# A change to a kernel

A Trainium2 kernel in raw Bass. Each change is traced through the code before it is run; then its result is given, and at the end why.

## The inputs

From the reference program:

~~~python
kernel_name = 'mk_decoder_preln_d1_seqx_r2_042e71'
~~~

The reference program's inputs, by name, type and shape:

~~~text
x: float32 [2, 2048, 512]
ctx_1024: float32 [2, 77, 512]
mask_BxS2_bk0: bool [2, 77]
L0_attn_Wq: float32 [512, 512]
L0_attn_bq: float32 [512]
L0_attn_Wk: float32 [512, 512]
L0_attn_bk: float32 [512]
L0_attn_Wv: float32 [512, 512]
L0_attn_bv: float32 [512]
L0_xattn_Wq: float32 [512, 32]
L0_xattn_bq: float32 [32]
L0_xattn_Wk: float32 [512, 32]
L0_xattn_bk: float32 [32]
L0_xattn_Wv: float32 [512, 32]
L0_xattn_bv: float32 [32]
L0_xattn_Wout: float32 [512, 512]
L0_xattn_bout: float32 [512]
L0_ffn_Wg: float32 [8, 512]
L0_ffn_W1: float32 [8, 512, 2048]
L0_ffn_W2: float32 [8, 1024, 512]
~~~

## The kernel

This version passes the check below. Parts that the changes do not touch are left out, as marked.

~~~python
from contextlib import ExitStack
import concourse.bass as bass
from concourse import mybir
F32 = mybir.dt.float32
F32R = mybir.dt.float32r
BF16 = mybir.dt.bfloat16
U32 = mybir.dt.uint32
I32 = mybir.dt.int32
U8 = mybir.dt.uint8
ALU = mybir.AluOpType
ACT = mybir.ActivationFunctionType
AX = mybir.AxisListType
P = 128
D = 512
KC = D // P
NB, S = 2, 2048
N = NB * S
GT = 512
NG = S // GT
TI = GT // P
# ... lines 21 to 24 left out
CK, XH = 77, 32
PADW = 96
EX, TOPK, INNER = 8, 2, 1024
CAP = int(N * TOPK * 1.25 / EX)
ET = CAP // P
FJ = INNER // P
W1P, W2P = FJ, FJ // 2
# ... lines 32 to 43 stand in the diff
    table = nc.dram_tensor("slot_table", (TABLE, 2), U32, kind="Internal").ap()
    base = 16512
    front_at, ffn_at, keep_at = [0], [0], [0]
    def place(name, shape, dt, cursor):
        size = 2 if dt == BF16 else 1 if dt == U8 else 4
        for n in shape[1:]:
            size *= n
        t = nc.alloc_sbuf_tensor_at(name, list(shape), dt, offset=base + cursor[0])
        cursor[0] += (size + 31) // 32 * 32
        return t
    def keep(name, shape, dt=F32):
        return place(name, shape, dt, keep_at)
    ident = keep("ident", [P, P])
    tri = keep("tri", [P, P], BF16)
    onesb = keep("onesb", [P, P], BF16)
# ... lines 59 to 66 left out
    wqk = keep("wqk", [P, KC, NB * PADW])
    wgp = keep("wgp", [P, KC, PADW])
    sbias = keep("sbias", [P, NB, CK])
    maskf = keep("maskf", [P, NB, CK])
    kv = keep("kv", [P, PAIRS, PW])
    half_neg = keep("half_neg", [P, TI])
# ... lines 73 to 75 left out
    iota8i = keep("iota8i", [P, EX], I32)
    tok = keep("tok", [P, TI, TOPK])
    toki = keep("toki", [P, TI, TOPK], I32)
# ... lines 79 to 88 stand in the diff
    den = keep("den", [P, 2, 2, 4])
    zz = keep("zz", [P, 2, 2, 4])
    smax = keep("smax", [P, TI])
    ssum = keep("ssum", [P, TI])
    sinv = keep("sinv", [P, TI])
    lg = keep("lg", [P, TI, EX])
    top = keep("top", [P, TI, EX])
    topi = keep("topi", [P, TI, EX], U32)
    gd = keep("gd", [P, TI])
    ge = keep("ge", [P, TI])
# ... lines 99 to 102 left out
    hot = keep("hot", [P, TI, EX], BF16)
    pos = keep("pos", [P, TI, EX])
# ... lines 105 to 121 left out
    def fr(name, shape, dt=F32):
        return place(name, shape, dt, front_at)
    wq_hi, wq_lo, wk_hi, wk_lo = (fr(n, [P, KC, D], F32R) for n in ("wq_hi", "wq_lo", "wk_hi", "wk_lo"))
    x_in = fr("x_in", [P, TI, D])
    xn = fr("xn", [P, TI, D])
# ... lines 127 to 142 left out
    xr = [fr(f"xr{i}", [P, TI, D]) for i in range(2)]
    xn2 = xn
    xn3 = fr("xn3", [P, TI, D])
    vp = fr("vp", [CK, NB * D])
    sc = fr("sc", [P, TI, CK])
    sT_at = front_at[0]
    sT = fr("sT", [CK, TI * P])
# ... lines 150 to 155 left out
    xT2 = alias("xT2", [P, KC, GT], F32, k_at)
    xT3 = alias("xT3", [P, KC, GT], F32, k_at + 8192)
# ... lines 158 to 174 left out
    def ff(name, shape, dt=F32):
# ... lines 176 to 189 left out
    assert base + ffn_at[0] <= nc.sbuf_usable_end, ffn_at
    with ExitStack() as ctx:
        pg = ctx.enter_context(nc.psum_tensor("pg", [P, 4, 512], F32))
        pt = [ctx.enter_context(nc.psum_tensor(f"pt{i}", [P, 512], F32)) for i in range(2)]
        pj = [ctx.enter_context(nc.psum_tensor(f"pj{i}", [P, 512], F32)) for i in range(2)]
        def sem(name):
            return ctx.enter_context(nc.semaphore(name))
# ... lines 197 to 202 left out
        s_xset = sem("xattn_psum_ready")
        s_xev = sem("xattn_copied")
        s_vpev = sem("vp_copied")
# ... lines 206 to 212 stand in the diff
        s_t = sem("xT_psum_ready")
        s_thi = sem("xT_hi_ready")
        s_tlo = sem("xT_lo_ready")
# ... lines 216 to 231 left out
        s_oev = sem("attn_scaled")
        s_xn2 = sem("xn2_ready")
        s_bt = sem("B_transposes_ready")
        s_btev = sem("B_transposes_copied")
        s_s = sem("scores_psum_ready")
        s_sev = sem("scores_copied")
# ... lines 238 to 240 left out
        s_e = sem("score_exp_ready")
        s_x2p = sem("xattn_out_psum_ready")
        s_x2t = sem("x2_tile_ready")
        s_xn3 = sem("xn3_ready")
        s_lgp = sem("logits_psum_ready")
        s_lgev = sem("logits_copied")
        s_gd = sem("gate_diff_ready")
        s_ge = sem("gate_exp_ready")
        s_hot = sem("onehot_ready")
        s_pos = sem("positions_psum_ready")
        s_posev = sem("positions_copied")
        s_dest = sem("slots_ready")
        s_scat = sem("slots_written")
        s_st = sem("x2_x3_stored")
# ... lines 255 to 282 left out
        def wait_alone(engine, semaphore, value):
            engine.to_reg(value)
            engine.wait_ge(s_const, 2)
            engine.wait_ge(semaphore, value)
        @block.sync
        def _(sp):
            for dst, src in ((wk_raw[:], wk.rearrange("(k p) n -> p k n", p=P)),
                             (wq_raw[:], wq.rearrange("(k p) n -> p k n", p=P))):
                sp.dma_start(dst, src).then_inc(s_setup_in, 16)
            sp.dma_start(x_in[:], x_g[0, 0]).then_inc(s_xin, 16)
            for dst, src in ((wv_sb[:], wv.rearrange("(k p) n -> p k n", p=P)),
# ... lines 294 to 299 left out
                sp.dma_start(dst, src).then_inc(s_setup_in, 16)
            sp.wait_ge(s_const, 1)
            sp.dma_start(table_t, tabinit[:].bitcast(U32)).then_inc(s_init, 16)
            sp.dma_start(x3d[N:N + P, :], zrow[:]).then_inc(s_init, 16)
            sp.dma_start(out[N:N + P, :], zrow[:]).then_inc(s_init, 16)
            sp.wait_ge(s_vpev, NB)
            sp.wait_ge(s_xev, 3)
            sp.wait_ge(s_init, 48)
            with sp.Fori(0, NB) as b:
                x_b = batch_of(x_g, b)
                out_b, x3_b = batch_of(out_g, b), batch_of(x3_g, b)
                for g in range(1, NG):
                    sp.wait_ge(s_xn, b * NG + g)
                    sp.dma_start(x_in[:], x_b[g]).then_inc(s_xin, 16)
                for g in range(2):
                    sp.dma_start(xr[g][:], x_b[g]).then_inc(s_xr, 16)
                    wait_alone(sp, s_xr, b * 16 * NG + 16 * (g + 1))
                wait_alone(sp, s_xn, b * NG + NG)
                with sp.If(b < NB - 1):
                    sp.dma_start(x_in[:], x_g[NB - 1, 0]).then_inc(s_xin, 16)
# ... lines 320 to 326 stand in the diff
                        sp.dma_start(xr[g % 2][:], x_b[g + 2]).then_inc(s_xr, 16)
            def piece(e, s):
                if s < W1P:
                    return w1[e, s]
                return w2[e].rearrange("(q f p) n -> q p f n", q=W2P, p=P)[s - W1P]
            def dst(s):
                t = stage[s % STG]
                return t[:] if s < W1P else t[:].rearrange("p (f n) -> p f n", f=2)
            sp.wait_ge(s_kv, NB)
            for s in range(WP):
                if s == STG:
                    sp.wait_ge(s_meta, 1)
                    sp.dma_start(etab_next[:], table_t[:, 0:ET]).then_inc(s_etab, 16)
                if s >= STG:
                    sp.wait_ge(s_w_lo, s - STG + 1)
                sp.dma_start(dst(s), piece(0, s)).then_inc(s_wst[s % STG], 16)
            with sp.Fori(1, EX) as e:
                sp.wait_ge(s_etc, e)
                sp.dma_start(etab_next[:], table_t[:, bass.ds(e * ET, ET)]).then_inc(s_etab, 16)
                for s in range(WP):
                    sp.wait_ge(s_w_lo, e * WP + s - STG + 1)
                    if s < W1P:
                        src = w1[bass.ds(e, 1), s].rearrange("o p n -> (o p) n")
                    else:
                        src = w2[bass.ds(e, 1)].rearrange("o (q f p) n -> (o q) p f n",
                                                          q=W2P, p=P)[s - W1P]
                    sp.dma_start(dst(s), src).then_inc(s_wst[s % STG], 16)
            sp.wait_ge(s_etc, EX)
            sp.dma_start(etab_next[:], table_t[:, EX * ET:(EX + 1) * ET]).then_inc(s_etab, 16)
            tiles = sp.value_load(meta[0:1, 1, EX:EX + 1], min_val=0, max_val=EX * ET)
            wait_alone(sp, s_add, 16 * tiles)
        @block.gpsimd
        def _(pool):
# ... lines 360 to 371 left out
            step(p.memset(onesb[:], 1.0))
            step(p.affine_select(out=tri[:], in_=onesb[:], compare_op=ALU.is_gt, fill=0.0, base=0,
# ... lines 374 to 376 left out
            p.memset(wqk[:], 0.0)
            p.memset(wgp[:], 0.0)
            p.memset(half_neg[:], -0.5)
            p.memset(half_pos[:], 0.5)
            p.memset(minus1[:], -1.0)
            p.memset(carry[:], 0.0)
# ... lines 383 to 389 left out
            with pool.Fori(0, NB) as b:
                n[0] = 0
                def link(ins):
                    n[0] += 1
# ... lines 394 to 404 stand in the diff
                        if g == 0 and i == 0:
                            ins = p.tensor_copy(k_sum[:], kf[i % 2][:])
                        else:
                            wait_alone(pool, s_ks, b * NG * TI + g * TI + i)
                            ins = p.tensor_tensor(k_sum[:], k_sum[:], kf[i % 2][:], ALU.add)
                        ins.then_inc(s_ks, 1)
                def sigma(g):
                    wait_alone(pool, s_s2, b * NG + g + 1)
                    link(p.tensor_scalar(sig[:, :, 0], mv2[:, :, 1], CK / (CK - 1.0), None, ALU.mult))
                    link(p.tensor_tensor(sig[:, :, 1], sig[:, :, 0], half_pos[:], ALU.pow))
                    link(p.tensor_scalar(sig[:, :, 2], sig[:, :, 1], SIG_EPS, None, ALU.add))
                    p.tensor_tensor(sig[:, :, 3], sig[:, :, 2], minus1[:], ALU.pow).then_inc(s_sig, 1)
                def scatter(g):
                    wait_alone(pool, s_dest, b * NG + g + 1)
                    for c in range(TI * TOPK):
                        p.indirect_dma_start(
                            out=table, out_offset=bass.IndirectOffsetOnAxis(ap=dest[:, c:c + 1], axis=0),
                            in_=pack[:, c, :], in_offset=None).then_inc(s_scat, 16)
                rsqrt_var()
                for g in range(NG):
# ... lines 425 to 439 stand in the diff
                    p.indirect_dma_start(
                        out=xg[:, i, :], out_offset=None, in_=x3d,
                        in_offset=bass.IndirectOffsetOnAxis(ap=src_tab[:, t0 + i, 0:1], axis=0)
# ... lines 443 to 446 left out
            with pool.Fori(0, EX) as e:
                count = pool.value_load(meta[0:1, 0, bass.ds(e, 1)], min_val=0, max_val=CAP)
                tb = pool.value_load(meta[0:1, 1, bass.ds(e, 1)], min_val=0, max_val=EX * ET)
# ... lines 450 to 453 left out
                def ahead(c, tiles, from_next):
                    wait_alone(pool, s_xet, tb + 4 * c + CHUNKS[c])
                    if from_next:
                        wait_alone(pool, s_etab, 16 * (e + 2))
                        gather(etab_next, 0, tiles)
                    else:
                        gather(etab, 4 * (c + 1), tiles)
                def add_rows(c):
                    for i in range(CHUNKS[c]):
# ... lines 463 to 465 left out
                        p.indirect_dma_start(
                            out=out, out_offset=bass.IndirectOffsetOnAxis(ap=etab[:, t, 0:1], axis=0),
                            in_=ost[i % 2][:], in_offset=None, compute_op=ALU.add).then_inc(s_add, 16)
# ... lines 469 to 483 left out
        def _(act):
            a = nc.scalar
            act.wait_ge(s_setup_in, 16 * SETUP_LOADS)
            a.activation(wk_hi[:], wk_raw[:], ACT.Copy).then_inc(s_whi, 1)
            a.activation(wq_hi[:], wq_raw[:], ACT.Copy).then_inc(s_whi, 1)
            act.wait_ge(s_const, 2)
            a.activation(ones_r[:], ones[0:1, :], ACT.Copy)
            a.activation(bk_hi[:], bk_row[:], ACT.Copy).then_inc(s_whi, 1)
            for b in range(NB):
                act.wait_ge(s_xset, 3 + b)
                a.activation(vp[:, b * D:(b + 1) * D], pg[0:CK, b, :], ACT.Copy).then_inc(s_vpev, 1)
            with act.Fori(0, NB) as b:
                JG = 2 * TI
                def turned_hi(g):
                    for k in range(KC):
                        act.wait_ge(s_t, b * NG * KC + g * KC + k + 1)
                        a.activation(xT_hi[:, k, :], pt[k % 2][:], ACT.Copy).then_inc(s_thi, 1)
                def job(g, j):
# ... lines 502 to 505 left out
                    bias = 0.0 if j < TI else bq_c[:, j - TI:j - TI + 1]
                    a.activation(fe[j % 2][:], pj[j % 2][:], ACT.Exp, bias=bias)
                    a.activation(frl[j % 2][:], pj[j % 2][:], ACT.Relu, bias=bias).then_inc(s_feat, 1)
                def khi(g, i):
                    act.wait_ge(s_fm, b * NG * JG + g * JG + i + 1)
                    a.activation(k_hi[:, i, :], kf[i % 2][:], ACT.Copy).then_inc(s_khi, 1)
                for g in range(NG):
                    turned_hi(g)
                    act.wait_ge(s_xn, b * NG + g + 1)
                    if g:
                        act.wait_ge(s_g, b * NG + g)
                    a.activation(xn_hi[:], xn[:], ACT.Copy).then_inc(s_xnhi, 1)
# ... lines 518 to 521 left out
                act.wait_ge(s_g, (b + 1) * NG)
                for c in range(2):
                    a.activation(gT[:, c, :], pg[:, c, :], ACT.Copy)
# ... lines 525 to 552 stand in the diff
                        w2_hi[:, 2 * (s - W1P):2 * (s - W1P) + 2].rearrange("p f n -> p (f n)"))
            def split(e, s, final=None):
                act.wait_ge(s_wst[s % STG], e * (16 * WP // STG) + 16 * (s // STG + 1))
                if final is not None:
                    act.wait_ge(s_h, final * FJ + s + 1)
                a.activation(w_dst(s), stage[s % STG][:], ACT.Copy).then_inc(s_w_hi, 1)
            def evac_x(first, tiles):
                for i in tiles:
                    act.wait_ge(s_xet, first + i + 1)
                    a.activation(xe_hi[:, :, i * P:(i + 1) * P],
                                 pt[i % 2][:].rearrange("p (k t) -> p k t", k=KC), ACT.Copy).then_inc(s_xehi, 1)
# ... lines 564 to 566 left out
            with act.Fori(0, EX) as e:
                count = act.value_load(meta[0:1, 0, bass.ds(e, 1)], min_val=0, max_val=CAP)
                tb = act.value_load(meta[0:1, 1, bass.ds(e, 1)], min_val=0, max_val=EX * ET)
                ib = act.value_load(meta[0:1, 2, bass.ds(e, 1)], min_val=0, max_val=EX * 3)
                def jobs(c):
                    w = CHUNKS[c] * P
                    act.wait_ge(s_y, tb + 4 * c)
                    for j in range(FJ + 1):
                        if j < FJ:
# ... lines 576 to 578 left out
                            a.activation(gl[j % 2][:, 0:w], pg[:, j % 2, 0:w], ACT.Gelu).then_inc(s_gl, 1)
                        if j >= 1:
                            act.wait_ge(s_hp, (ib + c) * FJ + j)
                            a.activation(hg_hi[:, j - 1, 0:w], hp[(j - 1) % 2][:, 0:w],
                                         ACT.Copy).then_inc(s_hghi, 1)
                        if c == 0 and 2 <= j < 2 + W2P:
                            split(e, W1P + j - 2)
                def outs(c, last, ahead):
                    per = W1P // CHUNKS[c]
                    following = tb + 4 * c + CHUNKS[c]
                    for i in range(CHUNKS[c]):
# ... lines 590 to 602 left out
                        a.activation(ost[i % 2][:], pj[i % 2][:], ACT.Copy,
                                     scale=etab[:, t, 1:2].bitcast(F32)).then_inc(s_yev, 1)
# ... lines 605 to 617 left out
        def _(pe):
# ... lines 619 to 622 left out
            mm = nc.tensor.matmul
# ... lines 624 to 634 left out
            mm(pt[1][:, NB * CK:2 * NB * CK], bq_b[:], kT[:], start=True, stop=True).then_inc(s_xset, 1)
            for b in range(NB):
                for r in range(KC):
                    mm(pg[0:CK, b, :], vT[:, b * CK:(b + 1) * CK], wout_sb[:, r, :], start=r == 0, stop=False)
                mm(pg[0:CK, b, :], ones[0:1, 0:CK], bout_sb[:], start=False, stop=True).then_inc(s_xset, 1)
# ... lines 640 to 643 left out
            with pe.Fori(0, NB) as b:
                JG = 2 * TI
                def turn(g):
                    pe.wait_ge(s_xn, b * NG + g + 1)
# ... lines 648 to 675 left out
                def gram(g):
                    pe.wait_ge(s_xnlo, b * NG + g + 1)
                    for i in range(TI):
                        pe.wait_ge(s_klo, b * NG * TI + g * TI + i + 1)
                        for c in range(KC):
                            m = slice(c * P, (c + 1) * P)
                            ins = three(pg[:, c, :], xn_hi[:, i, m], xn_lo[:, i, m], k_hi[:, i, :], k_lo[:, i, :],
# ... lines 683 to 692 left out
                mm(pj[0][0:1, :], ones[:, 0:1], k_sum[:], start=True, stop=True).then_inc(s_krow, 1)
                pe.wait_ge(s_krev, b + 1)
                for m in range(KC):
                    mm(pj[1][:, m:m + 1], ksum_row[0:1, m * P:(m + 1) * P], ones[0:1, 0:1], start=True, stop=True)
                pe.wait_ge(s_gev, b + 1)
                for m in range(KC):
                    cols = slice(m * P, (m + 1) * P)
                    for c in range(KC):
                        mm(pt[0][:, cols], gT[:, c, cols], wv_sb[:, c, cols], start=c == 0, stop=False)
# ... lines 702 to 707 stand in the diff
                            pe.wait_ge(s_oev, n - 1)
                        for q in range(PAIRS):
                            ins = mm(pg[:, 2 * (i % 2) + q // 2, (q % 2) * PW:(q % 2 + 1) * PW],
# ... lines 711 to 788 stand in the diff
                for i in tiles:
                    if i >= 2:
                        pe.wait_ge(s_xelo, first + i - 1)
                    for k in range(KC):
                        ins = nc.tensor.transpose(pt[i % 2][:, k * P:(k + 1) * P], xg[:, i, k * P:(k + 1) * P], ident[:])
                    ins.then_inc(s_xet, 1)
            turn_rows(0, range(CHUNKS[0]), CHUNKS[0])
            with pe.Fori(0, EX) as e:
                count = pe.value_load(meta[0:1, 0, bass.ds(e, 1)], min_val=0, max_val=CAP)
                tb = pe.value_load(meta[0:1, 1, bass.ds(e, 1)], min_val=0, max_val=EX * ET)
                ib = pe.value_load(meta[0:1, 2, bass.ds(e, 1)], min_val=0, max_val=EX * 3)
                def up(c, tiles):
                    w = tiles * P
                    pe.wait_ge(s_xelo, tb + 4 * c + CHUNKS[c])
                    for j in range(FJ):
# ... lines 804 to 807 left out
                        for half in range(2):
                            m = slice(half * P, (half + 1) * P)
                            for k in range(KC):
                                ins = three(pg[:, 2 * half + j % 2, 0:w], w1_hi[:, j, k, m], w1_lo[:, j, k, m],
# ... lines 812 to 853 left out
        def _(dve):
# ... lines 855 to 870 left out
            v.tensor_scalar(vT[:], pj[1][:, 0:NB * CK], xbv_sb[:], None, ALU.add).then_inc(s_xev, 1)
# ... lines 872 to 875 left out
            for m in range(KC):
                v.tensor_copy(wqk[:, m, :].rearrange("p (b c) -> p b c", b=NB)[:, :, 0:CK],
                              pt[m // 3][:, m % 3 * NB * CK:(m % 3 + 1) * NB * CK]
                              .rearrange("p (b c) -> p b c", b=NB))
            v.tensor_copy(sbias[:], pt[1][:, NB * CK:2 * NB * CK].rearrange("p (b c) -> p b c", b=NB)
                          ).then_inc(s_xev, 1)
            v.tensor_scalar(maskf[:].rearrange("p b c -> p (b c)"), mask_sb[:], -1e-32, None, ALU.mult)
# ... lines 883 to 885 left out
            v.tensor_copy(wgp[:, :, 0:EX], wg_sb[:]).then_inc(s_xev, 1)
            dve.wait_ge(s_xev, 3)
            with dve.Fori(0, NB) as b:
                n[0] = 0
                ns = [0]
                JG = 2 * TI
                def link(ins, alone=False):
# ... lines 893 to 914 stand in the diff
                        dve.wait_ge(s_thi, b * NG * KC + g * KC + k + 1)
                        low(xT_lo[:, k, :], pt[k % 2][:], xT_hi[:, k, :]).then_inc(s_tlo, 1)
                def job(g, j):
                    m = b * NG * JG + g * JG + j
                    dve.wait_ge(s_feat, m + 1)
                    if j < TI:
# ... lines 921 to 923 left out
                        dst = kf[j % 2][:]
                    else:
                        dst = qT[:, j - TI, g * GT:(g + 1) * GT]
                    v.scalar_tensor_tensor(dst, fe[j % 2][:], 1.0, frl[j % 2][:], ALU.min, ALU.add
# ... lines 928 to 934 stand in the diff
                    low(xn_lo[:], xn[:], xn_hi[:]).then_inc(s_xnlo, 1)
                    for j in range(JG):
                        job(g, j)
# ... lines 938 to 941 left out
                        if g + 1 < NG:
                            if j == 0:
                                stats_in(g + 1, range(2))
                            if j == 1:
                                link(stats_in(g + 1, range(2, TI)))
# ... lines 947 to 953 stand in the diff
                ins.then_inc(s_gev, 1)
                dve.wait_ge(s_kv, b + 1)
                kvp = pt[0][:].rearrange("p (q c) -> p q c", q=PAIRS)
                v.tensor_copy(kv[0:HD, :, 0:HD], kvp[0:HD, :, 0:HD])
                v.tensor_copy(kv[HD:P, :, HW:HW + HD], kvp[HD:P, :, HD:P])
                v.tensor_copy(kv[0:HD, :, HD], pj[1][0:HD, 0:PAIRS])
                v.tensor_copy(kv[HD:P, :, HW + HD], pj[1][HD:P, 0:PAIRS]).then_inc(s_kvev, 1)
                def attention_out(g):
                    x1 = xr[g % 2]
                    dve.wait_ge(s_xr, 16 * (b * NG + g + 1))
                    for pair in range(TI // 2):
                        for q in range(2):
                            dve.wait_ge(s_o, b * NG * TI + g * TI + 2 * pair + q + 1)
                            ins = v.tensor_scalar(den[:, q], pg[:, 2 * q:2 * q + 2, HD:HD + 3 * HW + 1:HW],
                                                  Z_EPS, None, ALU.add)
                        link(ins)
                        for q in range(2):
                            ins = v.reciprocal(zz[:, q], den[:, q])
                        link(ins)
                        for q in range(2):
                            v.tensor_tensor(
                                fe[q][:].rearrange("p (a h c) -> p a h c", a=2, h=4),
                                pg[:, 2 * q:2 * q + 2, 0:4 * HW].rearrange("p a (h w) -> p a h w", w=HW)[:, :, :, 0:HD],
                                zz[:, q].unsqueeze(3).broadcast_to([P, 2, 4, HD]), ALU.mult).then_inc(s_oev, 1)
                        dve.wait_ge(s_oev, b * NG * TI + g * TI + 2 * pair + 2)
                        for q in range(2):
                            i = 2 * pair + q
# ... lines 981 to 993 stand in the diff
                        ins = v.bn_stats(st2[:, i, :], sc[:, i, :])
                    link(ins, True)
# ... lines 996 to 1001 stand in the diff
                                              ALU.subtract, ALU.mult)
                    link(ins)
                    link(v.tensor_tensor(sc[:], sc[:], maskf[:, bass.ds(b, 1), :].broadcast_to([P, TI, CK]), ALU.add))
                    link(v.tensor_reduce(smax[:], sc[:], AX.X, ALU.max))
                    v.tensor_tensor(sc[:], sc[:], smax[:].unsqueeze(2).broadcast_to([P, TI, CK]),
# ... lines 1007 to 1032 stand in the diff
                        ins = v.max(top[:, i, :], lg[:, i, :])
                    link(ins, True)
                    for i in range(TI):
                        ins = v.max_index(topi[:, i, :], top[:, i, :], lg[:, i, :])
                    v.tensor_tensor(gd[:], top[:, :, 1], top[:, :, 0], ALU.subtract).then_inc(s_gd, 1)
                    dve.wait_ge(s_gd, b * NG + g + 1)
                    link(v.tensor_copy(ef[:], topi[:, :, 0:TOPK]))
                    link(v.tensor_tensor(oh[:].rearrange("p i k e -> p (i k) e"),
# ... lines 1041 to 1055 stand in the diff
                    link(v.tensor_scalar(kept[:], pe_[:], float(CAP), None, ALU.is_lt))
                    link(v.tensor_tensor(slot[:], slot[:], trash[:], ALU.subtract))
                    link(v.tensor_tensor(slot[:], slot[:], kept[:], ALU.mult))
                    dve.wait_ge(s_scat, 16 * TI * TOPK * (b * NG + g))
                    v.tensor_tensor(dest[:], slot[:].rearrange("p i k -> p (i k)"),
                                    trash[:].rearrange("p i k -> p (i k)"), ALU.add)
                    v.tensor_copy(pack[:, :, 0], tok[:].rearrange("p i k -> p (i k)"))
                    v.tensor_copy(pack[:].bitcast(F32)[:, :, 1],
                                  gate[:].rearrange("p i k -> p (i k)")).then_inc(s_dest, 1)
# ... lines 1065 to 1080 stand in the diff
            n[0] = 0
            step(v.tensor_scalar(cnt[:], carry[0:1, :], float(CAP), None, ALU.min))
            v.tensor_copy(metaf[:, 0, 0:EX], cnt[:])
            v.tensor_scalar(more[:, 0, :], cnt[:], float(CHUNKS[0] * P), None, ALU.is_gt)
            step(v.tensor_scalar(more[:, 1, :], cnt[:], float((CHUNKS[0] + CHUNKS[1]) * P), None, ALU.is_gt))
            v.scalar_tensor_tensor(need_i[:], more[:, 0, :], 1.0, more[:, 1, :], ALU.add, ALU.add)
            step(v.tensor_scalar(need_t[:], more[:, 0, :], float(CHUNKS[1]), float(CHUNKS[0]), ALU.mult, ALU.add))
            step(v.scalar_tensor_tensor(need_t[:], more[:, 1, :], float(CHUNKS[2]), need_t[:], ALU.mult, ALU.add))
            v.tensor_tensor_scan(metaf[:, 1, 1:EX + 1], need_t[:], zero8[:], 0.0, ALU.add, ALU.add)
            step(v.tensor_tensor_scan(metaf[:, 2, 1:EX + 1], need_i[:], zero8[:], 0.0, ALU.add, ALU.add))
# ... lines 1091 to 1101 left out
            def evac_x(first, tiles):
# ... lines 1103 to 1109 left out
            with dve.Fori(0, EX) as e:
# ... lines 1111 to 1113 left out
                def jobs(c):
                    w = CHUNKS[c] * P
                    for j in range(FJ + 1):
                        if j < FJ:
                            dve.wait_ge(s_gl, (ib + c) * FJ + j + 1)
                            dve.wait_ge(s_hglo, (ib + c) * FJ + max(j - 1, 0))
                            v.tensor_tensor(hp[j % 2][:, 0:w], gl[j % 2][:, 0:w], pg[:, 2 + j % 2, 0:w],
                                            ALU.mult).then_inc(s_hp, 1)
# ... lines 1122 to 1175 left out
~~~

## The check

Each version is built for the chip and then run in the instruction-level simulator with its race detector on. The run must end, and the outputs must be finite and agree with the reference within bounds. A version can fail by a data race, a semaphore race, a deadlock, NaN or inf, wrong values, a read of memory that it has not written, or a refusal by the build. The simulator fills memory that was never written with NaN and refuses most reads of bytes that still belong to an earlier tile.

## Change 1, to the kernel above

~~~diff
--- before.py
+++ after.py
@@ -32,12 +32,13 @@
 WP = W1P + W2P
 STG = 4
 CHUNKS = [4, 4, 2]
+POS = TI * PADW
 SLOTS = EX * CAP
 PHANTOM = CAP
 TRASH = SLOTS + PHANTOM
 TABLE = TRASH + N * TOPK
 LN_EPS, Z_EPS, SIG_EPS = 1e-5, 1e-6, 1e-8
-DVE_B, POOL_B = 112, 24
+DVE_B, POOL_B = 112, 32
 def decoder(nc, x, wq, wk, wv, bq, bk, bv, ctxT, xwqT, xbq, xwk, xbk, xwv4, xbv4, wout, bout,
             mask, wg, w1, w2, out):
     x3d = nc.dram_tensor("x3_rows", (N + P, D), F32, kind="Internal").ap()
@@ -79,10 +80,9 @@
     trash = keep("trash", [P, TI, TOPK])
     trashi = keep("trashi", [P, TI, TOPK], I32)
     carry = keep("carry", [P, EX])
-    st = keep("st", [P, TI, 6])
-    mv = keep("mv", [P, TI, 2])
-    rstd = keep("rstd", [P, TI])
-    var_e = keep("var_e", [P, TI])
+    st, mv = ([keep(f"{n}{q}", [P, TI, w]) for q in range(2)] for n, w in (("st", 6), ("mv", 2)))
+    var_e, rstd, neg_mean, shift = ([keep(f"{n}{q}", [P, TI]) for q in range(2)]
+                                    for n in ("var_e", "rstd", "neg_mean", "shift"))
     st2 = keep("st2", [P, TI, 6])
     mv2 = keep("mv2", [P, TI, 2])
     sig = keep("sig", [P, TI, 4])
@@ -206,7 +206,9 @@
         s_init = sem("dram_initialised")
         s_xin = sem("x_in_loaded")
         s_stat = sem("stats_ready")
+        s_stat2 = sem("second_stats_ready")
         s_rstd = sem("rstd_ready")
+        s_rstd2 = sem("second_rstd_ready")
         s_xn = sem("xn_ready")
         s_xnhi = sem("xn_hi_ready")
         s_xnlo = sem("xn_lo_ready")
@@ -320,7 +322,7 @@
                 for g in range(NG):
                     sp.wait_ge(s_x2t, (b * NG + g + 1) * TI)
                     sp.dma_start(out_b[g], xr[g % 2][:]).then_inc(s_st, 16)
-                    sp.wait_ge(s_xn3, b * NG + g + 1)
+                    sp.wait_ge(s_xn3, (b * NG + g + 1) * TI)
                     sp.dma_start(x3_b[g], xn3[:]).then_inc(s_st, 16)
                     wait_alone(sp, s_st, b * 32 * NG + 32 * (g + 1))
                     if g + 2 < NG:
@@ -394,11 +396,27 @@
                     ins.then_inc(s_pool, 1)
                     wait_alone(pool, s_pool, b * POOL_B + n[0])
                 ns = [0]
+                def inverse_std(q):
+                    link(p.tensor_scalar(var_e[q][:], mv[q][:, :, 1], LN_EPS, None, ALU.add))
+                    return p.tensor_tensor(rstd[q][:], var_e[q][:], half_neg[:], ALU.pow)
+                def shift_of(q):
+                    return p.tensor_tensor(shift[q][:], neg_mean[q][:], rstd[q][:], ALU.mult)
                 def rsqrt_var():
                     ns[0] += 1
-                    wait_alone(pool, s_stat, b * 3 * NG + ns[0])
-                    link(p.tensor_scalar(var_e[:], mv[:, :, 1], LN_EPS, None, ALU.add))
-                    p.tensor_tensor(rstd[:], var_e[:], half_neg[:], ALU.pow).then_inc(s_rstd, 1)
+                    wait_alone(pool, s_stat, b * 2 * NG + ns[0])
+                    inverse_std(0).then_inc(s_rstd, 1)
+                def norm2():
+                    ns[0] += 1
+                    wait_alone(pool, s_stat, b * 2 * NG + ns[0])
+                    p.tensor_scalar(neg_mean[0][:], mv[0][:, :, 0], -1.0, None, ALU.mult)
+                    link(inverse_std(0))
+                    shift_of(0).then_inc(s_rstd, 1)
+                def norm3(g):
+                    wait_alone(pool, s_stat2, b * NG + g + 1)
+                    wait_alone(pool, s_xn3, (b * NG + g) * TI)
+                    p.tensor_scalar(neg_mean[1][:], mv[1][:, :, 0], -1.0, None, ALU.mult)
+                    link(inverse_std(1))
+                    shift_of(1).then_inc(s_rstd2, 1)
                 def k_sums(g):
                     for i in range(TI):
                         wait_alone(pool, s_fm, b * NG * 2 * TI + g * 2 * TI + i + 1)
@@ -425,15 +443,15 @@
                     k_sums(g)
                     if g + 1 < NG:
                         rsqrt_var()
-                for g in range(NG + 1):
+                for g in range(NG + 2):
                     if g < NG:
-                        rsqrt_var()
-                    if g >= 1:
-                        rsqrt_var()
+                        norm2()
+                    if 1 <= g <= NG:
+                        norm3(g - 1)
                     if g < NG:
                         sigma(g)
-                    if g >= 1:
-                        scatter(g - 1)
+                    if g >= 2:
+                        scatter(g - 2)
                 assert n[0] == POOL_B, n[0]
             def gather(src_tab, t0, tiles):
                 for i in range(tiles):
@@ -525,28 +543,36 @@
                 act.wait_ge(s_krow, b + 1)
                 a.activation(ksum_row[:], pj[0][0:1, :], ACT.Copy).then_inc(s_krev, 1)
                 nt = [0]
+                BT = (2 * TI + 1) * NG
                 def turned(dst):
-                    for k in range(KC):
-                        nt[0] += 1
-                        act.wait_ge(s_bt, b * (2 * KC + 1) * NG + nt[0])
-                        a.activation(dst[:, k, :], pt[0][:], ACT.Copy).then_inc(s_btev, 1)
-                for g in range(NG + 1):
+                    bank = pt[nt[0] % 2]
+                    nt[0] += 1
+                    act.wait_ge(s_bt, b * BT + nt[0])
+                    a.activation(dst, bank[0:dst.shape[0]].rearrange("p (k t) -> p k t", t=P) if len(dst.shape) == 3
+                                 else bank[0:dst.shape[0], :], ACT.Copy).then_inc(s_btev, 1)
+                def normalise(dst, src, q, done, dstT):
+                    for i in range(TI + 1):
+                        if i < TI:
+                            a.activation(dst[:, i, :], src[:, i, :], ACT.Identity, bias=shift[q][:, i:i + 1],
+                                         scale=rstd[q][:, i:i + 1]).then_inc(done, 1)
+                        if i >= 1:
+                            turned(dstT[:, :, (i - 1) * P:i * P])
+                for g in range(NG + 2):
                     if g < NG:
-                        act.wait_ge(s_xn2, b * NG + g + 1)
-                        turned(xT2)
-                    if g >= 1:
-                        turned(xT3)
+                        act.wait_ge(s_rstd, b * 2 * NG + NG + g + 1)
+                        normalise(xn2, xr[g % 2], 0, s_xn2, xT2)
+                    if 1 <= g <= NG:
+                        act.wait_ge(s_rstd2, b * NG + g)
+                        act.wait_ge(s_st, 32 * (b * NG + g - 1))
+                        normalise(xn3, xr[(g - 1) % 2], 1, s_xn3, xT3)
+                    if g >= 2:
+                        act.wait_ge(s_gd, b * NG + g - 1)
+                        a.activation(ge[:], gd[:], ACT.Exp).then_inc(s_ge, 1)
                     if g < NG:
                         act.wait_ge(s_ex, b * NG + g + 1)
                         a.activation(sc[:], sc[:], ACT.Exp).then_inc(s_e, 1)
-                    if g >= 1:
-                        act.wait_ge(s_gd, b * NG + g)
-                        a.activation(ge[:], gd[:], ACT.Exp).then_inc(s_ge, 1)
-                    if g < NG:
-                        nt[0] += 1
-                        act.wait_ge(s_bt, b * (2 * KC + 1) * NG + nt[0])
-                        a.activation(sT[:], pt[0][0:CK, :], ACT.Copy).then_inc(s_btev, 1)
-                assert nt[0] == (2 * KC + 1) * NG
+                        turned(sT[:])
+                assert nt[0] == BT
             act.wait_ge(s_meta, 1)
             def w_dst(s):
                 return (w1_hi[:, s].rearrange("p k n -> p (k n)") if s < W1P else
@@ -702,6 +728,8 @@
                     ins = mm(pt[0][:, cols], ksum_row[0:1, cols], bv_row[0:1, cols], start=False, stop=True)
                 ins.then_inc(s_kv, 1)
                 def attend(g, tiles):
+                    if g >= 2 and tiles[0] == 0:
+                        pe.wait_ge(s_x2t, (b * NG + g - 1) * TI)
                     for i in tiles:
                         n = b * NG * TI + g * TI + i
                         if g or i >= 2:
@@ -711,78 +739,81 @@
                                      qT[:, q, g * GT + i * P:g * GT + (i + 1) * P], kv[:, q, :], start=True, stop=True)
                         ins.then_inc(s_o, 1)
                 nt = [0]
-                BT = (2 * KC + 1) * NG
-                def bank_free():
-                    if nt[0]:
-                        pe.wait_ge(s_btev, b * BT + nt[0])
+                BT = (2 * TI + 1) * NG
+                def bank():
+                    if nt[0] >= 2:
+                        pe.wait_ge(s_btev, b * BT + nt[0] - 1)
                     nt[0] += 1
-                def turn_b(src):
-                    for k in range(KC):
-                        bank_free()
-                        for i in range(TI):
-                            ins = nc.tensor.transpose(pt[0][:, i * P:(i + 1) * P], src[:, i, k * P:(k + 1) * P],
-                                                      ident[:])
-                        ins.then_inc(s_bt, 1)
+                    return pt[(nt[0] - 1) % 2]
+                def turn_and_multiply(src, done, turned, g, out, w, ready):
+                    for i in range(TI + 1):
+                        if i < TI:
+                            pe.wait_ge(done, (b * NG + g) * TI + i + 1)
+                            to = bank()
+                            for k in range(KC):
+                                ins = nc.tensor.transpose(to[:, k * P:(k + 1) * P], src[:, i, k * P:(k + 1) * P],
+                                                          ident[:])
+                            ins.then_inc(s_bt, 1)
+                        if i >= 1:
+                            pe.wait_ge(s_btev, b * BT + nt[0] - (1 if i < TI else 0))
+                            for k in range(KC):
+                                ins = mm(out[:, (i - 1) * PADW:i * PADW], turned[:, k, (i - 1) * P:i * P], w(k),
+                                         start=k == 0, stop=k == KC - 1)
+                    ins.then_inc(ready, 1)
                 def scores(g):
-                    pe.wait_ge(s_xn2, b * NG + g + 1)
-                    turn_b(xn2)
+                    if g:
+                        pe.wait_ge(s_sev, b * NG + g)
+                    if g >= 3:
+                        pe.wait_ge(s_posev, b * NG + g - 2)
+                    turn_and_multiply(xn2, s_xn2, xT2, g, pj[0],
+                                      lambda k: wqk[:, k, bass.ds(b * PADW, PADW)], s_s)
+                def logits(g):
+                    if g:
+                        pe.wait_ge(s_lgev, b * NG + g)
+                    turn_and_multiply(xn3, s_xn3, xT3, g, pj[1], lambda k: wgp[:, k, :], s_lgp)
+                def turn_exp(g):
+                    pe.wait_ge(s_e, b * NG + g + 1)
+                    to = bank()
+                    for i in range(TI):
+                        ins = nc.tensor.transpose(to[0:CK, i * P:(i + 1) * P], sc[:, i, :], ident[:])
+                    ins.then_inc(s_bt, 1)
+                def values(g):
                     pe.wait_ge(s_btev, b * BT + nt[0])
+                    pe.wait_ge(s_oev, (b * NG + min(g + 2, NG)) * TI)
                     for i in range(TI):
-                        for k in range(KC):
-                            ins = mm(pj[0][:, i * PADW:(i + 1) * PADW], xT2[:, k, i * P:(i + 1) * P],
-                                     wqk[:, k, bass.ds(b * PADW, PADW)], start=k == 0, stop=k == KC - 1)
-                    ins.then_inc(s_s, 1)
-                def values(g):
-                    pe.wait_ge(s_e, b * NG + g + 1)
-                    bank_free()
-                    for i in range(TI):
-                        ins = nc.tensor.transpose(pt[0][0:CK, i * P:(i + 1) * P], sc[:, i, :], ident[:])
-                    ins.then_inc(s_bt, 1)
-                    pe.wait_ge(s_btev, b * BT + nt[0])
-                    for i in range(TI):
-                        if i >= 2:
-                            pe.wait_ge(s_x2t, b * NG * TI + g * TI + i - 1)
-                        bank = pj[1] if i % 2 == 0 else pt[1]
-                        mm(bank[:], sT[:, i * P:(i + 1) * P], vp[:, bass.ds(b * D, D)],
+                        mm(pg[:, i, :], sT[:, i * P:(i + 1) * P], vp[:, bass.ds(b * D, D)],
                            start=True, stop=True).then_inc(s_x2p, 1)
-                def logits(g):
-                    pe.wait_ge(s_xn3, b * NG + g + 1)
-                    turn_b(xn3)
-                    pe.wait_ge(s_btev, b * BT + nt[0])
-                    if g + 1 < NG:
-                        pe.wait_ge(s_sev, b * NG + g + 2)
-                    for i in range(TI):
-                        for k in range(KC):
-                            ins = mm(pj[0][:, i * PADW:(i + 1) * PADW], xT3[:, k, i * P:(i + 1) * P], wgp[:, k, :],
-                                     start=k == 0, stop=k == KC - 1)
-                    ins.then_inc(s_lgp, 1)
                 def positions(g):
                     pe.wait_ge(s_hot, b * NG + g + 1)
-                    bank = pj[0]
+                    if g:
+                        pe.wait_ge(s_posev, b * NG + g)
+                    pe.wait_ge(s_sev, b * NG + min(g + 3, NG))
                     for i in range(TI):
                         for q in range(i + 1):
-                            mm(bank[:, i * EX:(i + 1) * EX], (tri if q == i else onesb)[:], hot[:, q, :],
+                            mm(pj[0][:, POS + i * EX:POS + (i + 1) * EX], (tri if q == i else onesb)[:], hot[:, q, :],
                                start=q == 0, stop=q == i)
                     for q in range(TI):
-                        ins = mm(bank[:, TI * EX:(TI + 1) * EX], onesb[:], hot[:, q, :], start=q == 0, stop=q == TI - 1)
+                        ins = mm(pj[0][:, POS + TI * EX:POS + (TI + 1) * EX], onesb[:], hot[:, q, :],
+                                 start=q == 0, stop=q == TI - 1)
                     ins.then_inc(s_pos, 1)
                 pe.wait_ge(s_kvev, b + 1)
                 attend(0, range(TI))
-                for g in range(NG + 1):
+                for g in range(NG + 2):
+                    if 1 <= g <= NG:
+                        values(g - 1)
                     if g < NG:
                         scores(g)
-                    if g >= 1:
+                    if 1 <= g <= NG:
                         logits(g - 1)
+                    if g >= 2:
+                        positions(g - 2)
                     if g + 1 < NG:
                         attend(g + 1, range(2))
-                    if g >= 1:
-                        positions(g - 1)
+                    if g < NG:
+                        turn_exp(g)
                     if g + 1 < NG:
                         attend(g + 1, range(2, TI))
-                    if g < NG:
-                        values(g)
-                    if g >= 1:
-                        pe.wait_ge(s_posev, b * NG + g)
+                assert nt[0] == BT
             pe.wait_ge(s_meta, 1)
             def turn_rows(first, tiles, total):
                 pe.wait_ge(s_xg, 16 * (first + total))
@@ -893,22 +924,21 @@
                     n[0] += 1
                     ins.then_inc(s_dve, 1)
                     (wait_alone if alone else wait)(dve, s_dve, b * DVE_B + n[0])
-                def aggregate():
+                def aggregate(q=0):
                     for i in range(TI):
-                        ins = v.bn_aggr(mv[:, i, :], st[:, i, :])
-                    ins.then_inc(s_stat, 1)
-                    ns[0] += 1
-                def normalise(dst, src):
-                    dve.wait_ge(s_rstd, b * 3 * NG + ns[0])
+                        ins = v.bn_aggr(mv[q][:, i, :], st[q][:, i, :])
+                    ins.then_inc(s_stat2 if q else s_stat, 1)
+                def normalise(g):
+                    dve.wait_ge(s_rstd, b * 2 * NG + g + 1)
                     for i in range(TI):
-                        ins = v.tensor_scalar(dst[:, i, :], src[:, i, :], mv[:, i, 0:1], rstd[:, i:i + 1],
+                        ins = v.tensor_scalar(xn[:, i, :], x_in[:, i, :], mv[0][:, i, 0:1], rstd[0][:, i:i + 1],
                                               ALU.subtract, ALU.mult)
-                    return ins
+                    ins.then_inc(s_xn, 1)
                 def stats_in(g, tiles):
                     if tiles[0] == 0:
                         dve.wait_ge(s_xin, 16 * (b * NG + g + 1))
                     for i in tiles:
-                        ins = v.bn_stats(st[:, i, :], x_in[:, i, :])
+                        ins = v.bn_stats(st[0][:, i, :], x_in[:, i, :])
                     return ins
                 def turned_lo(g):
                     for k in range(KC):
@@ -928,7 +958,7 @@
                                            ).then_inc(s_fm, 1)
                 link(stats_in(0, range(TI)), True)
                 aggregate()
-                normalise(xn, x_in).then_inc(s_xn, 1)
+                normalise(0)
                 for g in range(NG):
                     turned_lo(g)
                     dve.wait_ge(s_xnhi, b * NG + g + 1)
@@ -947,7 +977,7 @@
                             if j == 2:
                                 aggregate()
                             if j == 5:
-                                normalise(xn, x_in).then_inc(s_xn, 1)
+                                normalise(g + 1)
                 dve.wait_ge(s_g, (b + 1) * NG)
                 for c in range(2, KC):
                     ins = v.tensor_copy(gT[:, c, :], pg[:, c, :])
@@ -981,13 +1011,12 @@
                             ins = v.tensor_tensor(x1[:, i, :], x1[:, i, :], fe[q][:], ALU.add)
                         link(ins)
                         for q in range(2):
-                            ins = v.bn_stats(st[:, 2 * pair + q, :], x1[:, 2 * pair + q, :])
+                            ins = v.bn_stats(st[0][:, 2 * pair + q, :], x1[:, 2 * pair + q, :])
                     link(ins, True)
                     aggregate()
-                    normalise(xn2, x1).then_inc(s_xn2, 1)
-                def softmax(g):
+                def score_stats(g):
                     dve.wait_ge(s_s, b * NG + g + 1)
-                    v.tensor_tensor(sc[:], pj[0][:, 0:TI * PADW].rearrange("p (i c) -> p i c", c=PADW)[:, :, 0:CK],
+                    v.tensor_tensor(sc[:], pj[0][:, 0:POS].rearrange("p (i c) -> p i c", c=PADW)[:, :, 0:CK],
                                     sbias[:, bass.ds(b, 1), :].broadcast_to([P, TI, CK]), ALU.add).then_inc(s_sev, 1)
                     dve.wait_ge(s_sev, b * NG + g + 1)
                     for i in range(TI):
@@ -996,6 +1025,7 @@
                     for i in range(TI):
                         ins = v.bn_aggr(mv2[:, i, :], st2[:, i, :])
                     ins.then_inc(s_s2, 1)
+                def softmax(g):
                     dve.wait_ge(s_sig, b * NG + g + 1)
                     for i in range(TI):
                         ins = v.tensor_scalar(sc[:, i, :], sc[:, i, :], mv2[:, i, 0:1], sig[:, i, 3:4],
@@ -1007,26 +1037,24 @@
                                     ALU.subtract).then_inc(s_ex, 1)
                 def cross_out(g):
                     x2 = xr[g % 2]
-                    dve.wait_ge(s_e, b * NG + g + 1)
-                    link(v.tensor_reduce(ssum[:], sc[:], AX.X, ALU.add))
-                    link(v.reciprocal(sinv[:], ssum[:]))
                     for i in range(TI + 1):
                         m = b * NG * TI + g * TI + i
                         if i < TI:
                             dve.wait_ge(s_x2p, m + 1)
-                            bank = pj[1] if i % 2 == 0 else pt[1]
-                            v.scalar_tensor_tensor(x2[:, i, :], bank[:], sinv[:, i:i + 1], x2[:, i, :],
+                            v.scalar_tensor_tensor(x2[:, i, :], pg[:, i, :], sinv[:, i:i + 1], x2[:, i, :],
                                                    ALU.mult, ALU.add).then_inc(s_x2t, 1)
                         if i >= 1:
                             dve.wait_ge(s_x2t, m)
-                            ins = v.bn_stats(st[:, i - 1, :], x2[:, i - 1, :])
+                            ins = v.bn_stats(st[1][:, i - 1, :], x2[:, i - 1, :])
                     link(ins, True)
-                    aggregate()
-                    dve.wait_ge(s_st, 32 * (b * NG + g))
-                    normalise(xn3, x2).then_inc(s_xn3, 1)
+                    aggregate(1)
+                def sums(g):
+                    dve.wait_ge(s_e, b * NG + g + 1)
+                    link(v.tensor_reduce(ssum[:], sc[:], AX.X, ALU.add))
+                    link(v.reciprocal(sinv[:], ssum[:]))
                 def route(g):
                     dve.wait_ge(s_lgp, b * NG + g + 1)
-                    v.tensor_copy(lg[:], pj[0][:, 0:TI * PADW].rearrange("p (i c) -> p i c", c=PADW)[:, :, 0:EX]
+                    v.tensor_copy(lg[:], pj[1][:, 0:TI * PADW].rearrange("p (i c) -> p i c", c=PADW)[:, :, 0:EX]
                                   ).then_inc(s_lgev, 1)
                     wait_alone(dve, s_lgev, b * NG + g + 1)
                     for i in range(TI):
@@ -1041,15 +1069,16 @@
                                          ef[:].rearrange("p i k -> p (i k)").unsqueeze(2).broadcast_to([P, TI * TOPK, EX]),
                                          iota8[:].unsqueeze(1).broadcast_to([P, TI * TOPK, EX]), ALU.is_equal))
                     v.tensor_tensor(hot[:], oh[:, :, 0, :], oh[:, :, 1, :], ALU.add).then_inc(s_hot, 1)
+                def gates(g):
                     dve.wait_ge(s_ge, b * NG + g + 1)
                     link(v.tensor_scalar(gs[:], ge[:], 1.0, None, ALU.add))
                     link(v.reciprocal(gate[:, :, 0], gs[:]))
                     link(v.tensor_tensor(gate[:, :, 1], ge[:], gate[:, :, 0], ALU.mult))
                 def place_tokens(g):
                     dve.wait_ge(s_pos, b * NG + g + 1)
-                    link(v.tensor_tensor(pos[:], pj[0][:, 0:TI * EX].rearrange("p (i e) -> p i e", e=EX),
+                    link(v.tensor_tensor(pos[:], pj[0][:, POS:POS + TI * EX].rearrange("p (i e) -> p i e", e=EX),
                                          carry[:].unsqueeze(1).broadcast_to([P, TI, EX]), ALU.add))
-                    v.tensor_tensor(carry[:], pj[0][:, TI * EX:(TI + 1) * EX], carry[:], ALU.add).then_inc(s_posev, 1)
+                    v.tensor_tensor(carry[:], pj[0][:, POS + TI * EX:POS + (TI + 1) * EX], carry[:], ALU.add).then_inc(s_posev, 1)
                     link(v.tensor_tensor(ohp[:], oh[:], pos[:].unsqueeze(2).broadcast_to([P, TI, TOPK, EX]), ALU.mult))
                     link(v.tensor_reduce(pe_[:], ohp[:], AX.X, ALU.add))
                     v.scalar_tensor_tensor(slot[:], ef[:], float(CAP), pe_[:], ALU.mult, ALU.add)
@@ -1065,16 +1094,21 @@
                     dve.wait_ge(s_dest, b * NG + g + 1)
                     v.tensor_scalar(tok[:], tok[:], float(GT), None, ALU.add)
                     link(v.tensor_scalar(trash[:], trash[:], float(GT * TOPK), None, ALU.add))
-                for g in range(NG + 1):
+                for g in range(NG + 2):
                     if g < NG:
                         attention_out(g)
-                    if g >= 1:
+                    if 1 <= g <= NG:
                         cross_out(g - 1)
+                    if g >= 2:
+                        route(g - 2)
+                    if g < NG:
+                        score_stats(g)
+                    if g >= 2:
+                        gates(g - 2)
+                        place_tokens(g - 2)
                     if g < NG:
                         softmax(g)
-                    if g >= 1:
-                        route(g - 1)
-                        place_tokens(g - 1)
+                        sums(g)
                 assert n[0] == DVE_B, n[0]
             dve.wait_ge(s_scat, 16 * TI * TOPK * NB * NG)
             dve.wait_ge(s_st, 32 * NB * NG)
~~~

### Trace

1. Hunks in order.
- Constants: `POS` = 4·96 = 384; `POOL_B` 24→32; `DVE_B` stays 112.
- `st`, `mv`, `var_e`, `rstd` are doubled; `neg_mean` and `shift` are new.
- New semaphores `s_stat2`, `s_rstd2`.
- SP: the `s_xn3` wait is scaled by TI.
- Pool: `norm2`, `norm3`; `s_stat` stride 2·NG; loop of NG+2 trips.
- ACT: normalises into `xn2`/`xn3`, copies alternate `pt[0]`/`pt[1]`, BT = 36.
- PE: `attend` waits on `s_x2t`; `bank()`, `turn_and_multiply`; values go to `pg`, logits to `pj[1]`, positions to `pj[0][:, POS:]`.
- DVE: phase-B `normalise` is gone; `score_stats`, `sums`, `gates` are split out; new order.

2. Counts per batch, NG=4, TI=4.
- Pool links: phase A 4 × 1; `norm2` 2×4, `norm3` 2×4, `sigma` 3×4; total 32 = `POOL_B`. The old total was 4+8+12 = 24.
- DVE links are only moved, so 112 stands.
- `s_stat`: 4 + 4 = 2·NG; `s_rstd` the same; `s_stat2`, `s_rstd2` 4 each.
- `s_bt`/`s_btev`: (4+4+1)·4 = 36 = BT.
- `s_xn2`, `s_xn3`: 16 each; SP waits 4, 8, 12, 16.

3. Bank order. PE takes banks for scores(g) ×4, logits(g−1) ×4, `turn_exp(g)` ×1. ACT calls `turned` in the same sequence. Both pick parity of the old `nt`. PE's third bank use waits `s_btev ≥ 1`, the copy of the first use, same bank. In `turn_and_multiply`, i=1 has nt=2 and waits 1 (tile 0 copied); i=4 waits nt (tile 3). These agree.

4. Deadlock? Trip by trip for b=0.
- g=0: PE attend(0) tiles 2, 3 wait `s_oev` 1, 2 from DVE attention_out(0). Then `s_stat` 5, Pool norm2, ACT normalise, PE scores(0), DVE score_stats(0), Pool sigma(0), softmax(0), exp, `turn_exp(0)`. attend(1, 0..1) waits `s_oev` 3, 4, already met. attend(1, 2..3) waits 5, 6 from DVE attention_out(1), which follows sums(0), which needs only `s_e` 1.
- g=1: values(0) waits `s_oev ≥ 8` (attention_out(1)); cross_out(0) follows. Pool norm3(0) waits `s_stat2` 1 and `s_xn3 ≥ 0`.
- g=2: positions(0) waits `s_hot` 1 and `s_sev ≥ 3`; DVE runs route(0), then score_stats(2), which needs `s_s` 3, issued before positions. gates(0) needs `s_ge` 1; ACT reaches it after normalise(xn3, 1), whose `s_st ≥ 32` needs `s_x2t` 4 and `s_xn3` 4, both earlier.
- g=3: scores(3) waits `s_posev ≥ 1` from DVE trip 2.
- g=5: route(3), positions(3) with `s_sev ≥ 4`, place_tokens(3) with `s_scat` from scatter(2), issued in Pool trip 4 after `s_dest` 3.
No cycle appears.

5. PSUM banks.
- `pg`: values(g) waits for all `s_oev` of group g+1. attend(g+2) waits `s_x2t ≥ (g+1)·4`, all of cross_out(g). attend(1) precedes any values.
- `pj[0]`: scores occupy columns 0..383, positions 384..423 of 512. scores(g) waits `s_sev` g and `s_posev` g−2, the latest place_tokens. positions(g) waits `s_sev` g+3, the latest score read. Each group opens with `start=True` and runs alone; the Trainium skill (PSUM — Partial Sum Buffer) says such a start clears bits, not data, so finished columns survive.
- `pj[1]`: logits(g) waits `s_lgev` g. logits(0) follows `s_kvev`.
- Batch edge: PE no longer waits `s_posev` at the end. `turn` of the next batch waits `s_xn`, raised by DVE after place_tokens(3) and its link waits.

6. `mv[0]`, `rstd[0]`, `shift[0]`. aggregate(g+1) against Pool's reads in norm2(g): DVE passed `s_s` g+1, which follows `s_xn2`, `s_rstd` and Pool's links. That also orders ACT's reads of `rstd[0]` before norm2(g+1). `neg_mean[0]` has no link of its own, but the two links of `inverse_std` come after it on Pool and before `shift_of`.

7. `mv[1]`: aggregate(1) in cross_out(g−1), DVE trip g, against Pool's reads in norm3(g−2), Pool trip g−1. DVE waited `s_sig` g in softmax(g−1), and sigma(g−1) follows norm3(g−2) and its links. This holds up to g−1 = 3, the last cross_out. `rstd[1]` is closed by `wait_alone(pool, s_xn3, ...)`.

8. `xr`, `xn2`, `xn3`.
- cross_out(g) writes `xr` after `s_x2p`, which follows scores(g) and ACT's `s_xn2`.
- The reload of `xr[g%2]` follows SP's `s_xn3` and `s_st` waits.
- ACT rewrites `xn2` after `s_rstd`; its earlier `s_bt` waits cover PE's transposes of the previous group.
- `xn3` is covered by `s_st` for the store and `s_bt` for PE.
- `xn2 = xn` against phase A: normalise of the next batch is after DVE's `s_s` waits.

9. `xT2`, `xT3`, `sT`: does ACT overwrite them while PE still reads? The write of `xT2` tile 0 waits `s_bt` of a transpose issued after the previous score matmuls. The Trainium skill (TensorE: Matmul & The Clock Gate) states matmuls start and end in program order and a transpose is a matmul, so that increment covers them. `sT` is covered likewise: `turn_exp(g)` follows values(g−1). The lines that define `alias` and `k_at` are left out.

10. `sc`. score_stats(g+1) overwrites `sc`; `turn_exp(g)` reads it. DVE has passed `s_x2p` in cross_out(g), and values(g) follows `turn_exp(g)` and waits `s_btev`. For g+1 ≤ 3 cross_out(g) sits earlier in the same trip. sums(g) reads `sc` after `s_e` and is linked. `sinv` is read in cross_out(g), trip g+1, before sums(g+1) at the end of that trip, with link waits between.

11. Routing state. route(g−2), gates, place_tokens share a trip, so `oh`, `ef`, `gate` match. `gd` is rewritten in route(g−1) after gates(g−2) waited `s_ge`. `ge` is rewritten after `s_gd`, which follows the linked reads in gates. `hot` is rewritten after `s_pos`. The first reader of `slot` lies as before.

12. Same-engine neighbours. On ACT, `normalise` writes `xn2` tiles read only by PE under `done`. Exp on `sc` then `turned(sT)` touch different bytes and wait `s_bt`. On DVE, score_stats' aggregate into `mv2` is read in softmax after `s_sig`, which follows `s_s2`. `st2` and `st[1]` writes are linked before aggregation. attention_out's `st[0]` writes follow many waits after the prior aggregate.

13. Operands and values. ACT Identity with [P,1] fp32 bias and scale: the Trainium skill (ScalarE: Activation LUTs) allows per-partition pointers for both, giving x·rstd − mean·rstd, equal to the old form within rounding. `turned`: a 3-D dst [128,4,128] pairs with `p (k t) -> p k t`; `sT[:]` is 2-D [77,512] from `bank[0:77]`, columns all written. Pool touches SBUF only. SBUF growth is under 1 KiB; the total cannot be formed.

14. Semaphore races. `s_xn2`, `s_xn3`, `s_btev` each have one incrementing engine, ACT. `s_st ≥ 32·k` on ACT counts two DMAs, and SP waits that same full count before issuing more. `s_xr` waits are unchanged in form; the reload of xr for g+2 is issued after SP's `s_st` wait.

15. Weighing. No unordered pair, miscount or cycle was found. The riskiest new accesses are ACT's overwrite of `xT2`, closed through `act.wait_ge(s_bt, b * BT + nt[0])` and PE order, and `pg` shared by values and attend, closed by the `s_oev` and `s_x2t` waits. A data race through left-out lines is the residual risk. The forecast is a pass.

Verdict before the run: it passes the check (chance of passing: 70 in 100).

### Result

The version passed the check.

## Why change 1 passed

A near version failed with a data race:

~~~text
PsumBankConflict: PSUM bank conflict (core 0): PE WRITE(pj0) and the earlier DVE READ(pj0) both use PSUM bank 6, partitions 0-31, and nothing orders them: the earlier instruction is DVE instruction #284 and engine PE is only synchronized with DVE instructions through #283.
Prior Instruction I-8129 : DVE TensorTensor wait:S[scores_psum_ready]>=R[DVE_tmp_7560] out=[dt.float32@sc_147_set:[[308, 128], [1, 308]]] in=[dt.float32@pj0_set:[[512, 128], [96, 4], [1, 77]], dt.float32@sbias_62_set:R[DVE_tmp_7863][[154, 128], [0, 4], [1, 77]]] op=AluOpType.add  update:S[scores_copied]++1
[cut]
~~~

From that version to this one:

~~~diff
--- before.py
+++ after.py
@@ -764,4 +764,6 @@
                     if g:
                         pe.wait_ge(s_sev, b * NG + g)
+                    if g >= 3:
+                        pe.wait_ge(s_posev, b * NG + g - 2)
                     turn_and_multiply(xn2, s_xn2, xT2, g, pj[0],
                                       lambda k: wqk[:, k, bass.ds(b * PADW, PADW)], s_s)
@@ -786,4 +788,5 @@
                     if g:
                         pe.wait_ge(s_posev, b * NG + g)
+                    pe.wait_ge(s_sev, b * NG + min(g + 3, NG))
                     for i in range(TI):
                         for q in range(i + 1):
~~~

The tightest place is `pj[0]`, one 512-column bank. The change puts scores in columns 0..383 and positions in 384..423, and lets PE run positions(g) after scores(g+2) and logits(g+1) in the same trip. The deciding rule comes from the PSUM page cited in step 5: two engines on one bank and quadrant collide even at disjoint columns, so the guard goes by bank. The message applies the same rule.

`pe.wait_ge(s_sev, b * NG + min(g + 3, NG))` holds positions(g) until DVE's score read has finished: values 3, 4, 4, 4 for b=0. Without it, positions(g) waits only on `s_hot`, raised at the end of route(g), and for g ≥ 1 on `s_posev` from the trip before; score_stats(g+2) comes right after route(g) on DVE. That fits the message: PE knows DVE through #283, and #284, I-8129, is the `pj0` read that updates `scores_copied`. The PE write is cut off. In this phase only `scores` and `positions` write `pj[0]`, and `scores` waits on `s_sev` in both versions, so the write belongs to `positions`; positions(0) is the first that can meet a score read.

The other added line, `pe.wait_ge(s_posev, b * NG + g - 2)`, also puts scores(3) behind place_tokens(0)'s reads of that bank, as the `s_oev` wait in values(2) already does; its removal alone was not run. The kernel before the change needed no such wait in positions: `logits` waited `s_sev` before it. The pass settles nothing about the chip.

The trace in hindsight. The forecast was right. Step 5 decided it: it paired scores with `s_sev` and `s_posev`, and positions with `s_sev` g+3 (the code caps it at NG); the last two are the waits the near version lacks. It never stated the bank-wide collision rule, and step 15 ranked `xT2` and `pg` as riskiest rather than `pj[0]`. A recount gives 32 links, BT 36, 16 increments of `s_xn3`. Steps 5 (batch edge, rest of `turn`), 9 (aliases) and 13 (SBUF total) rested on left-out lines; step 2 took 112 without counting. The run settles those for the simulator and the build only.

To carry over. When a change packs two results into disjoint columns of one PSUM bank and reorders the stages, check each TensorE write against the latest VectorE read of either region, not only its own columns.
